# A change to a kernel

A Trainium2 kernel in Tile for eight cores. Each change is traced through the code before it is run; then its result is given, and at the end why.

## The inputs

From the reference program:

~~~python
kernel_name = 'mk_conv_attn_hybrid_d2_conv_nchw256_r4_ddac19'
~~~

The reference program's inputs, by name, type and shape, before any split over the cores:

~~~text
x: bfloat16 [4, 64, 56, 56]
L0_conv_w1c: bfloat16 [32, 64]
L0_conv_b1c: bfloat16 [32]
L0_conv_w2c: bfloat16 [32, 64]
L0_conv_b2c: bfloat16 [32]
L0_conv_w3c: bfloat16 [64, 64]
L0_conv_b3c: bfloat16 [64]
L0_conv_bn1_g: bfloat16 [32]
L0_conv_bn1_b: bfloat16 [32]
L0_conv_bn1_m: bfloat16 [32]
L0_conv_bn1_v: bfloat16 [32]
L0_conv_cw1: bfloat16 [32, 32]
L0_conv_bn2_g: bfloat16 [32]
L0_conv_bn2_b: bfloat16 [32]
L0_conv_bn2_m: bfloat16 [32]
L0_conv_bn2_v: bfloat16 [32]
L0_conv_cw2: bfloat16 [8, 32]
L0_conv_cw2_b: bfloat16 [8]
L1_attn_att_w: bfloat16 [192]
L1_attn_z_w: bfloat16 [64, 128]
L1_attn_z_b: bfloat16 [64]
L1_attn_r_w: bfloat16 [64, 128]
L1_attn_r_b: bfloat16 [64]
L1_attn_f_w: bfloat16 [64, 128]
L1_attn_f_b: bfloat16 [64]
L1_ffn_Wg: bfloat16 [64, 8]
L1_ffn_bg: bfloat16 [8]
L1_ffn_W1: bfloat16 [8, 64, 256]
L1_ffn_b1: bfloat16 [8, 256]
L1_ffn_W2: bfloat16 [8, 256, 64]
L1_ffn_b2: bfloat16 [8, 64]
~~~

## The kernel

This version passes the check below. Parts that the changes do not touch are left out, as marked.

~~~python
import contextlib
import numpy as np
import concourse.bass as bass
from concourse import mybir
AF = mybir.ActivationFunctionType
ALU = mybir.AluOpType
AX = mybir.AxisListType
BF = mybir.dt.bfloat16
HF = mybir.dt.float16
F32 = mybir.dt.float32
NODE = 128
SAFE_LIMIT = 75.0 ** 2 / 128
def input_shard_spec():
    return {"x": (("core_a", "core_b"), None, None, None)}
def _tables():
# ... lines 16 to 21 left out
    same = (g[:, None] == g[None, :]).astype(float) / 64
# ... lines 23 to 49 left out
    off = {n: i * 128 for i, n in enumerate(names)}
# ... lines 51 to 54 left out
def win(t, off, dims):
    a = t[:]
    return bass.AP(tensor=a.tensor, offset=a.offset + off, ap=[list(a.ap[0])] + [list(d) for d in dims])
def dram(t, off, dims):
    a = t[:]
    return bass.AP(tensor=a.tensor, offset=a.offset + off, ap=[list(d) for d in dims])
def _pair_sends(tc, cc, sem, src, dst):
    from concourse.libnrt import PhysicalAddress, get_dma_mask_from_physical, logical_to_physical_core_id
    from concourse.kernels.custom_comms.operand import DstId, remote_transfer
    inc = None
    for arm in tc.SwitchCoreId([mybir.EngineType.Pool], n=NODE):
        lg = arm.logical
        rank = lg % 8
        ps = logical_to_physical_core_id(lg, arm.node_id_4, trn_type="TRN2")
        pd = logical_to_physical_core_id(lg - rank + (rank ^ 1), arm.node_id_4, trn_type="TRN2")
        pa = PhysicalAddress.from_phys(pd)
        mask = get_dma_mask_from_physical(ps, pd)
        n = bin(mask).count("1")
        assert inc in (None, n)
        inc = n
# ... lines 75 to 86 stand in the diff
        V.tensor_copy(idb[:], C("ident"))
        one2 = SL.tile([2, 128], BF, name="one2")
        V.memset(one2[:], 1.0)
# ... lines 90 to 122 stand in the diff
                A.activation(pe[0:n, :], sc[0:n, 0:392], AF.Exp)
                mm(pa[:, 0:392], vsl[0:n, c, :], pe[0:n, :], start=c == 0, stop=c == 24)
            rd = SL.tile([64, 392], F32, name="rd_s")
            V.reciprocal(rd[:], pa[64:128, 0:392])
            V.tensor_tensor(slow[64 * h:64 * h + 64, 392 * b:392 * b + 392], pa[0:64, 0:392], rd[:], op=ALU.mult)
def kernel(tc, ins, outs):
    nc = tc.nc
    V, A, T, G, S = nc.vector, nc.scalar, nc.tensor, nc.gpsimd, nc.sync
    act = A.activation
    mm = T.matmul
    tt = V.tensor_tensor
    arr, off, mk = _tables()
# ... lines 135 to 138 left out
    st = contextlib.ExitStack()
    with st:
        P = st.enter_context(tc.sbuf_pool(name="sb", bufs=1))
        xs = P.tile([128, 34, 56], BF, name="xs")
        xi = x[0]
        ct = P.tile([128, arr.shape[1]], HF, name="ct")
# ... lines 145 to 149 left out
        S.dma_start(out=xs[0:64, 3:17, :], in_=xi[:, 0:14, :])
        A.dma_start(out=xs[64:128, 0:17, :], in_=xi[:, 25:42, :])
        G.dma_start(out=ct[:, 0:512], in_=tab[:, 0:512])
        S.dma_start(out=xs[0:64, 17:34, :], in_=xi[:, 14:31, :])
        A.dma_start(out=xs[64:128, 17:31, :], in_=xi[:, 42:56, :])
        for i, n in enumerate(("w1c", "w2c")):
            G.dma_start(out=wn[32 * i:32 * i + 32, :], in_=ins["L0_conv_" + n][:, :])
        G.dma_start(out=wn[64:128, :], in_=ins["L0_conv_w3c"][:, :])
        A.preload_act_table_set("natural_log_exp_and_others")
        S.dma_start(out=mkt[:], in_=tmk[bass.ds(pid, 1), :].rearrange("o p -> p o"))
        pn = ["bn1_g", "bn1_v", "bn2_g", "bn2_v", "bn1_b", "bn1_m", "bn2_b", "bn2_m", "b1c", "b2c"]
        for i, n in enumerate(pn):
            (G, S)[i % 2].dma_start(out=prow[i:i + 1, :], in_=dram(ins["L0_conv_" + n], 0, [[32, 1], [1, 32]]))
        S.dma_start(out=xs[0:64, 0:3, :], in_=xi[:, 3:0:-1, :])
        A.dma_start(out=xs[64:128, 31:34, :], in_=xi[:, 54:51:-1, :])
        A.dma_start(out=c1[:], in_=dram(ins["L0_conv_cw1"], 0, [[0, 4], [32, 32], [1, 32]]))
        G.dma_start(out=c2[:], in_=dram(ins["L0_conv_cw2"], 0, [[32, 8], [0, 4], [1, 32]]))
        S.dma_start(out=ct[:, 512:], in_=tab[:, 512:])
        def C(n, rows=slice(0, 128), w=128, o=0):
            return ct[rows, off[n] + o:off[n] + o + w]
        eps = P.tile([128, 1], F32, name="eps")
        V.memset(eps[:], 1e-5)
        t1 = P.tile([128, 2, 392], HF, name="t1")
        xta = P.tile([128, 2, 1568], HF, name="xta")
        pr2 = P.tile([128, 8], F32, name="pr2")
        conv = contextlib.ExitStack()
        CP = conv.enter_context(tc.sbuf_pool(name="conv", bufs=1))
# ... lines 177 to 191 left out
        S.dma_start(out=b3row[:], in_=dram(ins["L0_conv_b3c"], 0, [[64, 1], [1, 64]]))
        with tc.psum_pool(name="pp", bufs=1, reuse_waits="tile") as PP:
# ... lines 194 to 214 left out
            pg = PP.tile([128, 2], F32, name="pg")
# ... lines 216 to 251 left out
            pv = PP.tile([128, 2, 512], F32, name="pv")
# ... lines 253 to 305 left out
        S.dma_start(out=arow[:], in_=dram(ins["L1_attn_att_w"], 64, [[64, 1], [1, 128]]))
        wg = P.tile([64, 3, 2, 128], BF, name="wg")
        for i, n in enumerate(("z", "r", "f")):
            S.dma_start(out=wg[:, i, 1, :], in_=ins["L1_attn_%s_w" % n][:, :])
        w1s = P.tile([128, 8, 256], BF, name="w1s")
        w1v = ins["L1_ffn_W1"][:, :, :].rearrange("e d h -> d e h")
        S.dma_start(out=w1s[0:64, :, :], in_=w1v)
        S.dma_start(out=w1s[64:128, :, :], in_=w1v)
        w2s = P.tile([128, 8, 2, 64], BF, name="w2s")
        for cc_ in range(2):
            S.dma_start(out=w2s[:, :, cc_, :], in_=ins["L1_ffn_W2"][:, 128 * cc_:128 * cc_ + 128, :].rearrange("e h d -> h e d"))
        b1n = P.tile([16, 128], BF, name="b1n")
        S.dma_start(out=b1n[:], in_=ins["L1_ffn_b1"][:, :].rearrange("e (c h) -> (e c) h", c=2))
        b2s = P.tile([8, 64], BF, name="b2s")
        S.dma_start(out=b2s[:], in_=ins["L1_ffn_b2"][:, :])
        wgt = P.tile([128, 8], BF, name="wgt")
        for h in range(2):
            S.dma_start(out=wgt[64 * h:64 * h + 64, :], in_=ins["L1_ffn_Wg"][:, :])
        bgb = P.tile([98, 8], BF, name="bgb")
        S.dma_start(out=bgb[:], in_=dram(ins["L1_ffn_bg"], 0, [[0, 98], [1, 8]]))
        a2 = P.tile([1, 2, 64], F32, name="a2")
        ab_ = P.tile([1, 4], F32, name="ab_")
        unsafe_i = P.tile([1, 1], mybir.dt.int32, name="unsafe_i")
        slow = P.tile([128, 784], HF, name="slow")
        srow = P.tile([1, 128], F32, name="srow")
        sfe = P.tile([128, 1], F32, name="sfe")
        prs = P.tile([128, 2], F32, name="prs")
# ... lines 333 to 336 left out
        uv = u[:].rearrange("p (a b) -> p a b", b=56)
        x3f = x3p[:].rearrange("p s a b -> p (s a) b")
        G.tensor_copy(x3f[:, :, 0:3], x3f[:, :, 6:3:-1])
        G.tensor_copy(x3f[:, :, 59:62], x3f[:, :, 57:54:-1])
        x4f = x4[:].rearrange("p s a b -> p s (a b)")
        x3e = x3p[:].rearrange("p s a b -> p s (a b)")
        for kk in range(4):
            for g in range(4):
# ... lines 345 to 350 stand in the diff
        G.tensor_copy(identf[:], C("ident"))
        identb = CP.tile([128, 128], BF, name="identb")
        G.tensor_copy(identb[:], C("ident"))
        mxb = [CP.tile([128, 392], BF, name="mxb%d" % i) for i in range(2)]
        mx = [CP.tile([128, 392], F32, name="mx%d" % i) for i in range(2)]
        mxT = [CP.tile([98, 4, 32], F32, name="mxT%d" % i) for i in range(2)]
        for i in range(2):
            G.memset(mxb[i][64:128, :], 0.0)
# ... lines 359 to 365 stand in the diff
                    k = dy * 7 + slot[min(4 * j + kk, 6)]
                    mm(pl[32 * kk:32 * kk + 32, 0:392], w2bd[:], y2[:, k, :], start=True, stop=stop, skip_group_check=True)
            def sub(eng, o, n, src, dy):
                eng.tensor_tensor(o[:].rearrange("p k (a b) -> p k a b", b=56), uv.unsqueeze(1).to_broadcast([128, n, 7, 56]),
                                  win(src, dy * 62, [[2, n], [62, 7], [1, 56]]), op=ALU.subtract)
# ... lines 371 to 377 stand in the diff
                for i in range(4):
                    M[dy * 7 + i] = de[:, i, :]
            def diffs2(dy):
                do = dt_[dy]
                V.tensor_scalar(do[:], do[:], 0.0, None, op0=ALU.max)
                for i in range(4, 7):
                    M[dy * 7 + i] = do[:, i - 4, :]
            late = []
            def rowmax(blk, q):
                pl = P1.tile([128, 512], F32, name="plm")
                logits(pl, q, True)
                late.append((blk, q, pl))
            def rowmax2():
                for blk, q, pl in late:
# ... lines 392 to 394 left out
                    else:
                        tt(m[:], pl[:, 0:392], m[:], op=ALU.max)
                late.clear()
            def soft(dy):
                blk = int(dy >= NB)
                E = Es[dy] = WP.tile([128, 2, 392], HF, name="E", bufs=7)
                for j in range(2):
                    pl = PQ.tile([128, 512], F32, name="pl", bufs=2)
                    logits(pl, 2 * dy + j, False)
# ... lines 404 to 410 stand in the diff
                    (A if blk and g == 3 else S).dma_start(out=w[:, g].rearrange("p a b -> p (a b)"), in_=src)
            def prod(q):
                dy, j = quads[q]
                n = 128 - 32 * j
                pool = q in pool_q
                eng = G if pool else V
                pd = Pd[q] = WP.tile([128, 2, 1568], HF, name="pdg" if pool else "pd", bufs=2 if pool else 3)
                for s in range(2):
                    xin = win(x4, s * 34 * 62 + dy * 62 + 4 * j, [[62 * 7, 4], [62, 7], [1, 56]])[0:n]
                    win_ = Ws[dy][0:n, :, j, :].rearrange("p g (a b) -> p g a b", b=56)
                    eng.tensor_tensor(pd[0:n, s, :].rearrange("p (g a b) -> p g a b", g=4, b=56), win_, xin, op=ALU.mult)
            def accum(pacc, q, start, stop):
                n = 128 - 32 * quads[q][1]
                for s in range(2):
                    for g in range(4):
                        mm(pacc[32 * g:32 * g + 32, s, 0:392], C("selA", slice(0, n), 32), Pd[q][0:n, s, 392 * g:392 * g + 392],
                           start=start, stop=stop, skip_group_check=True)
            def summed(pS, dy, start, stop):
                for j in range(2):
                    n = 128 - 32 * j
                    for g in range(4):
                        mm(pS[32 * g:32 * g + 32, 0:392], C("selS", slice(0, n), 32, 32 * g), Es[dy][0:n, j, :],
                           start=start and j == 0, stop=stop and j == 1, skip_group_check=True)
            def guard():
                br2 = P.tile([5, 2, 64], BF, name="br2")
                G.tensor_copy(br2[:], brow[:].unsqueeze(1).to_broadcast([5, 2, 64]))
                pgd = PQ.tile([128, 512], F32, name="pgd", tag="pl", bufs=2)
                mm(pgd[:, 0:5], br2[:].rearrange("p a b -> p (a b)"), C("ident", slice(0, 5), 5), start=True, stop=True, skip_group_check=True)
                mm(pgd[:, 6:7], srow[:], onef[:], start=True, stop=True, skip_group_check=True)
                V.tensor_copy(pr2[:, 0:5], pgd[:, 0:5])
# ... lines 441 to 446 stand in the diff
                G.tensor_scalar(ab_[:, 1:2], ab_[:, 1:2], 64.0, None, op0=ALU.mult)
                G.tensor_tensor(ab_[:, 2:3], ab_[:, 0:1], ab_[:, 1:2], op=ALU.add)
                G.tensor_scalar(ab_[:, 3:4], ab_[:, 2:3], SAFE_LIMIT, None, op0=ALU.is_gt)
                G.tensor_copy(unsafe_i[:], ab_[:, 3:4])
                G.tensor_scalar(ab_[:, 3:4], ab_[:, 3:4], -1.0, 1.0, op0=ALU.mult, op1=ALU.add)
                G.tensor_copy(srow[:], ab_[:, 3:4].to_broadcast([1, 128]))
            def residual(P1):
# ... lines 454 to 479 left out
            ET = mybir.EngineType
            with tc.psum_pool(name="p1", bufs=2) as P1, tc.manual_schedule(engines={ET.PE, ET.Activation, ET.DVE}):
# ... lines 482 to 491 left out
                for k in range(0, 49, 2):
                    n = min(2, 49 - k)
                    py = P1.tile([128, 2, 512], F32, name="py")
# ... lines 495 to 507 left out
                        f()
                        m += 1
                    if ahead2 < 7 and k + 2 >= 7 * ahead2:
                        diffs2(ahead2)
                        ahead2 += 1
                    if ahead < 7 and k + 10 >= 7 * ahead:
                        diffs(ahead)
# ... lines 515 to 520 stand in the diff
                        f()
                rowmax2()
            with tc.psum_pool(name="p2", bufs=1) as P2, tc.manual_schedule(engines={ET.PE, ET.Activation, ET.DVE}):
                paccA = P2.tile([128, 2, 512], F32, name="paccA")
                prod(1)
                prod(0)
                mxh = urgent(combine1, 1)
# ... lines 528 to 535 left out
                prod(4)
                accum(paccA, 3, False, False)
                soft(6)
                prod(6)
                accum(paccA, 4, False, False)
                accum(paccA, 1, False, False)
                prod(7)
# ... lines 543 to 562 stand in the diff
                rS = WP.tile([128, 392], F32, name="rS", bufs=1)
# ... lines 564 to 573 stand in the diff
                    mm(paccB[:, s, 0:392], C("ident"), aA[:, s, :], start=False, stop=False, skip_group_check=True)
                prod(12)
# ... lines 576 to 655 stand in the diff
                nf = min(c1_, 24) - c0
# ... lines 657 to 675 stand in the diff
                n = 128 if gr[0] < 24 else 64
                if gr[0] == 0:
                    pac[qb] = PB.tile([128, 2, 512], F32, name="pacc2", tag="acc")
                pacc = pac[qb]
                for j, c in enumerate(gr):
                    for o in range(0, n, 64):
                        for m in range(2):
                            mm(pacc[64 * m:64 * m + 64, o // 64, 0:392], vt[o:o + 64, c, 64 * h + 64 * m:64 * h + 64 * m + 64], pe[o:o + 64, j, :],
                               start=c == 0, stop=c == 24 - o // 64, skip_group_check=True)
                if gr[0] == 24:
                    nu = slice(64 * h, 64 * h + 64)
                    de = slice(64 - 64 * h, 128 - 64 * h)
                    av = PX.tile([128, 392], F32, name="av", bufs=2)
                    V.tensor_copy(av[:], pacc[:, 0, 0:392])
                    tt(av[:], pacc[:, 1, 0:392], av[:], op=ALU.add)
# ... lines 691 to 806 stand in the diff
~~~

## The check

Each version is built for the chip and then run in the instruction-level simulator with its race detector on. The run must end, and the outputs must be finite and agree with the reference within bounds. A version can fail by a data race, a semaphore race, a deadlock, NaN or inf, wrong values, a read of memory that it has not written, or a refusal by the build. The simulator fills memory that was never written with NaN and refuses most reads of bytes that still belong to an earlier tile. Tile gives a tile its slot at its first write; tiles of one tag take their slots in the order in which the code first writes them, while other ready work may be reordered; a deadlock over slots is found when the kernel is built. The race detector takes semaphore waits and drains, with what follows from them, as order. Queue order serves between TensorE's matmuls and transposes, except in the row-tile case below; on another engine it does not order a compute instruction's write after an earlier compute instruction's read, whatever the distance. It also counts as data races, when nothing orders them, two engines on one PSUM bank and 32-partition quadrant, reads included; two matmuls from different row tiles of one tiling mode into one bank and quadrant; and two Pool instructions in which different Q7 cores both read or both write the same 16 partitions, the cores being counted from each operand's start partition. A wait on an engine's compute instruction covers its earlier compute instructions. Most reads of SBUF or PSUM bytes last written under another tensor's name are refused, padding included.

## Change 1, to the kernel above

~~~diff
--- before.py
+++ after.py
@@ -75,12 +75,12 @@
         cc.remote_dma_fused([remote_transfer(
             dst_ids=[DstId(rid=pa.rid, pnc=pa.pnc)], dma_engine_mask=mask, remote_sem=sem.sem, src=src, dst=dst)])
     return inc
-def _slow_attention(tc, xall, xta, pr2, C, slow):
+def _slow_attention(tc, PA, xall, xta, pr2, C, slow):
     nc = tc.nc
     V, A, T, G = nc.vector, nc.scalar, nc.tensor, nc.gpsimd
     mm = T.matmul
     chunks = [(128 * c, 128 if c < 24 else 64) for c in range(25)]
-    with tc.sbuf_pool(name="slw", bufs=1) as SL, tc.psum_pool(name="slp", bufs=1) as PL:
+    with tc.sbuf_pool(name="slw", bufs=1) as SL:
         qs = SL.tile([64, 1568], HF, name="qs")
         V.tensor_scalar(qs[:], xta[0:64, 0, :], pr2[0:64, 1:2], pr2[0:64, 0:1], op0=ALU.mult, op1=ALU.add)
         idb = SL.tile([128, 128], BF, name="idb")
@@ -90,33 +90,33 @@
         vsl = SL.tile([128, 25, 128], HF, name="vsl")
         V.memset(vsl[:, :, 64:128], 1.0)
         for c, (o, n) in enumerate(chunks):
-            pv = PL.tile([128, 64], HF, name="pv_s")
+            pv = PA.tile([128, 64], HF, name="pv_s", tag="sc")
             T.transpose(pv[0:n, :], xall[0:64, o:o + n], C("ident", slice(0, 64), 64))
             V.tensor_copy(vsl[0:n, c, 0:64], pv[0:n, :])
         for qb in range(4):
             h, b = divmod(qb, 2)
-            mm4 = SL.tile([98, 4, 2], F32, name="mm4")
+            mm4 = SL.tile([98, 4, 4], F32, name="mm4")
             nm = SL.tile([98, 4, 2], BF, name="nm")
             for t in range(4):
                 q0 = 392 * qb + 98 * t
-                for k in range(2):
-                    ps = PL.tile([98, 4, 512], F32, name="ps_s")
-                    for j in range(4):
-                        mm(ps[:, j, 0:392], qs[:, q0:q0 + 98], xall[0:64, 1568 * k + 392 * j:1568 * k + 392 * j + 392], start=True, stop=True)
-                    V.tensor_reduce(mm4[:, t, k:k + 1], ps[:, :, 0:392], axis=AX.XY, op=ALU.max)
+                for k in range(4):
+                    ps = PA.tile([98, 3, 512], F32, name="ps_s", tag="sc")
+                    for j in range(2):
+                        mm(ps[:, j, 0:392], qs[:, q0:q0 + 98], xall[0:64, 784 * k + 392 * j:784 * k + 392 * j + 392], start=True, stop=True)
+                    V.tensor_reduce(mm4[:, t, k:k + 1], ps[:, 0:2, 0:392], axis=AX.XY, op=ALU.max)
             m1 = SL.tile([98, 4, 1], F32, name="m1")
-            V.tensor_tensor(m1[:], mm4[:, :, 0:1], mm4[:, :, 1:2], op=ALU.max)
+            V.tensor_reduce(m1[:], mm4[:], axis=AX.X, op=ALU.max)
             V.tensor_scalar(m1[:], m1[:], -1.0, None, op0=ALU.mult)
             V.tensor_copy(nm[:, :, 0:1], m1[:])
             V.tensor_tensor(nm[:, :, 1:2], m1[:], nm[:, :, 0:1], op=ALU.subtract)
-            pn = PL.tile([2, 392], BF, name="pn_s")
+            pn = PA.tile([2, 392], BF, name="pn_s", tag="sc")
             for t in range(4):
                 T.transpose(pn[:, 98 * t:98 * t + 98], nm[:, t, :], idb[0:98, 0:98])
             nr = SL.tile([2, 392], BF, name="nr")
             V.tensor_copy(nr[:], pn[:])
-            pa = PL.tile([128, 512], F32, name="pa_s")
+            pa = PA.tile([128, 512], F32, name="pa_s", tag="sc")
+            sc = PA.tile([128, 512], F32, name="sc_s", tag="sc")
             for c, (o, n) in enumerate(chunks):
-                sc = PL.tile([128, 512], F32, name="sc_s")
                 mm(sc[0:n, 0:392], xall[0:64, o:o + n], qs[:, 392 * qb:392 * qb + 392], start=True, stop=False)
                 mm(sc[0:n, 0:392], one2[:, 0:n], nr[:], start=False, stop=True)
                 pe = SL.tile([128, 392], BF, name="pe_s")
@@ -345,6 +345,13 @@
                 n = 62 * (13 if g == 3 else 7)
                 o = kk if g == 0 else 0
                 S.dma_start(out=x4f[32 * kk:32 * kk + 32, :, 434 * g - kk + o:434 * g - kk + n], in_=x3e[32 * g:32 * g + 32, :, o:n])
+        wgT = P.tile([128, 3, 2, 64], BF, name="wgT")
+        b1T = P.tile([128, 16], F32, name="b1T")
+        vt = P.tile([128, 25, 192], HF, name="vt")
+        G.memset(vt[:, :, 64:128], 1.0)
+        for i in range(3):
+            G.tensor_copy(wg[:, i, 0, 0:64], wg[:, i, 1, 64:128])
+            G.tensor_copy(wg[:, i, 0, 64:128], wg[:, i, 1, 0:64])
         quads = [(dy, j) for dy in range(7) for j in range(2)]
         NB = 4
         identf = CP.tile([128, 128], F32, name="identf")
@@ -359,7 +366,7 @@
         slot = [0, 4, 1, 5, 2, 6, 3]
         with tc.sbuf_pool(name="wp", bufs=2) as WP, tc.psum_pool(name="pq", bufs=1) as PQ:
             M, Es, Ws, Pd = {}, {}, {}, {}
-            pool_q = (1, 5, 9)
+            pool_q = (1, 5, 9, 11)
             def logits(pl, q, stop):
                 dy, j = quads[q]
                 for kk in range(4):
@@ -371,7 +378,7 @@
             dt_ = {}
             def diffs(dy):
                 de = WP.tile([128, 4, 392], HF, name="de", bufs=3)
-                do = dt_[dy] = WP.tile([128, 3, 392], HF, name="do", bufs=3)
+                do = dt_[dy] = WP.tile([128, 3, 392], HF, name="do", bufs=2)
                 sub(V, de, 4, vp, dy)
                 V.tensor_scalar(de[:], de[:], 0.0, None, op0=ALU.max)
                 sub(G if dy in (1, 2, 3, 4, 5) else V, do, 3, vs, dy)
@@ -404,7 +411,7 @@
                     for kk in range(4):
                         mm(pl[32 * kk:32 * kk + 32, 0:392], C("negbc", w=32, o=32 * kk), mxb[blk][:], start=False, stop=True, skip_group_check=True)
                     act(E[:, j, :], pl[:, 0:392], AF.Exp)
-                w = Ws[dy] = WP.tile([128, 4, 2, 392], HF, name="w", bufs=6)
+                w = Ws[dy] = WP.tile([128, 4, 2, 392], HF, name="w", bufs=5)
                 st_ = E[:].ap[0][0]
                 for g in range(4):
                     src = bass.AP(tensor=E[:].tensor, offset=E[g:g + 1].offset, ap=[[4 * st_, 32], [0, 4], [1, 784]])
@@ -441,6 +448,15 @@
                 V.tensor_copy(sfe[:], pgd[:, 6:7])
                 G.tensor_scalar(pr2[:, 5:7], pr2[:, 3:5], 0.5, None, op0=ALU.mult)
                 G.tensor_scalar(prs[:], pr2[:, 0:2], sfe[:], None, op0=ALU.mult)
+            def wprep():
+                pgt = PQ.tile([128, 3, 2, 64], BF, name="pgt", tag="pl", bufs=2)
+                for i in range(3):
+                    for j in range(2):
+                        T.transpose(pgt[:, i, j, :], wg[:, i, j, :], identb[0:64, 0:64])
+                V.tensor_copy(wgT[:], pgt[:])
+                pb1 = PQ.tile([128, 16], BF, name="pb1", tag="pl", bufs=2)
+                T.transpose(pb1[:], b1n[:], identb[0:16, 0:16])
+                V.tensor_copy(b1T[:], pb1[:])
             def guard0():
                 V.tensor_reduce(ab_[:, 0:1], a2[:, 0, :], axis=AX.X, op=ALU.add)
                 V.tensor_reduce(ab_[:, 1:2], a2[:, 1, :], axis=AX.X, op=ALU.max)
@@ -515,6 +531,8 @@
                         ahead += 1
                     if k == 20:
                         guard()
+                    if k == 24:
+                        wprep()
                 for _, f in bg:
                     rowmax2()
                     if f:
@@ -543,20 +561,22 @@
                 accum(paccA, 6, False, False)
                 accum(paccA, 7, False, False)
                 prod(9)
+                prod(11)
                 pSA = P2.tile([128, 512], F32, name="pSA")
                 pSB = P2.tile([128, 512], F32, name="pSB")
                 paccB = P2.tile([128, 2, 512], F32, name="paccB")
-                for dy in range(NB):
-                    summed(pSA, dy, dy == 0, dy == NB - 1)
-                for dy in range(NB, 7):
-                    summed(pSB, dy, dy == NB, False)
                 pal = PQ.tile([128, 512], F32, name="pal", tag="pl", bufs=2)
                 mm(pal[:, 0:392], C("selS", slice(0, 64)), mxb[0][0:64, :], start=True, stop=False)
                 mm(pal[:, 0:392], C("nselS", slice(0, 64)), mxb[1][0:64, :], start=False, stop=True)
                 al = WP.tile([128, 392], HF, name="al", bufs=1)
                 act(al[:], pal[:, 0:392], AF.Exp)
+                for dy in range(NB):
+                    summed(pSA, dy, dy == 0, dy == NB - 1)
                 prod(8)
+                for dy in range(NB, 7):
+                    summed(pSB, dy, dy == NB, False)
                 accum(paccB, 8, True, False)
+                prod(10)
                 sA = WP.tile([128, 392], HF, name="sA", bufs=1)
                 tt(sA[:], pSA[:, 0:392], al[:], op=ALU.mult)
                 mm(pSB[:, 0:392], C("ident"), sA[:], start=False, stop=True, skip_group_check=True)
@@ -564,10 +584,7 @@
                 act(rS[:], pSB[:, 0:392], AF.Ln)
                 act(rS[:], rS[:], AF.Exp, scale=-1.0)
                 accum(paccA, 5, False, True)
-                prod(10)
                 accum(paccB, 10, False, False)
-                prod(11)
-                accum(paccB, 11, False, False)
                 aA = WP.tile([128, 2, 392], HF, name="aA", bufs=1)
                 tt(aA[:], paccA[:, :, 0:392], al[:].unsqueeze(1).to_broadcast([128, 2, 392]), op=ALU.mult)
                 for s in range(2):
@@ -576,80 +593,76 @@
                 accum(paccB, 12, False, False)
                 accum(paccB, 9, False, False)
                 prod(13)
+                accum(paccB, 11, False, False)
                 accum(paccB, 13, False, True)
                 tn = WP.tile([128, 2, 392], HF, name="tn", bufs=1)
                 tt(tn[:], paccB[:, :, 0:392], rS[:].unsqueeze(1).to_broadcast([128, 2, 392]), op=ALU.mult)
                 tt(t1[:], tn[:], xres[:], op=ALU.add)
         conv.close()
         AT = st.enter_context(tc.sbuf_pool(name="att", bufs=1))
-        t1b = AT.tile([128, 784], HF, name="t1b")
-        with tc.psum_pool(name="p3", bufs=1) as P3:
-            pc_ = P3.tile([128, 2, 512], F32, name="pc_")
-            for so in range(2):
-                for si in range(2):
-                    mm(pc_[:, so, 0:392], C("Csame" if so == si else "Cdiff"), t1[:, si, :], start=si == 0, stop=si == 1)
-            sq = AT.tile([128, 2, 392], BF, name="sq")
-            act(sq[:], pc_[:, :, 0:392], AF.Square)
-            pvar = P3.tile([128, 512], F32, name="pvar")
-            for s in range(2):
-                mm(pvar[:, 0:392], C("J32"), sq[:, s, :], start=s == 0, stop=s == 1)
-            rs = AT.tile([128, 392], F32, name="rs")
-            act(rs[:], pvar[:, 0:392], AF.Ln, bias=eps[:])
-            act(rs[:], rs[:], AF.Exp, scale=-0.5)
-            xn = AT.tile([128, 2, 392], HF, name="xn")
-            tt(xn[:], pc_[:, :, 0:392], rs[:].unsqueeze(1).to_broadcast([128, 2, 392]), op=ALU.mult)
-            prl = P3.tile([128, 4, 512], F32, name="prl")
-            for s in range(2):
-                for g in range(4):
-                    mm(prl[:, g, 0:392], C("R%d" % s, slice(32 * g, 32 * g + 32)), xn[32 * g:32 * g + 32, s, :],
-                       start=s == 0, stop=s == 1, skip_group_check=True)
-            xo = xta[:, 0, :].rearrange("p (g n) -> p g n", g=4)
-            act(xo[:, 0:2, :], prl[:, 0:2, 0:392], AF.Copy)
-            V.tensor_copy(xo[:, 2:4, :], prl[:, 2:4, 0:392])
+        ET = mybir.EngineType
+        sq = AT.tile([128, 2, 2, 196], BF, name="sq")
+        rs = AT.tile([128, 2, 196], F32, name="rs")
+        xn = AT.tile([128, 2, 2, 196], HF, name="xn")
+        t1b = [AT.tile([128, 392], HF, name="t1b%d" % b) for b in range(2)]
+        with tc.psum_pool(name="p3", bufs=2, reuse_waits="tile") as P3:
+            for f in range(2):
+                fs = slice(196 * f, 196 * f + 196)
+                pc_ = P3.tile([128, 2, 256], F32, name="pc_")
+                for so in range(2):
+                    for si in range(2):
+                        mm(pc_[:, so, 0:196], C("Csame" if so == si else "Cdiff"), t1[:, si, fs], start=si == 0, stop=si == 1)
+                act(sq[:, f], pc_[:, :, 0:196], AF.Square)
+                pvar = P3.tile([128, 512], F32, name="pvar")
+                for s in range(2):
+                    mm(pvar[:, 0:196], C("J32"), sq[:, f, s, :], start=s == 0, stop=s == 1)
+                act(rs[:, f, :], pvar[:, 0:196], AF.Ln, bias=eps[:])
+                act(rs[:, f, :], rs[:, f, :], AF.Exp, scale=-0.5)
+                tt(xn[:, f], pc_[:, :, 0:196], rs[:, f, :].unsqueeze(1).to_broadcast([128, 2, 196]), op=ALU.mult)
+                xo = xta[:, 0, :].rearrange("p (g n) -> p g n", g=4)
+                for k in range(2):
+                    prl = P3.tile([128, 2, 512], F32, name="prl%d" % k, bufs=1)
+                    for s in range(2):
+                        for g in (2 * k, 2 * k + 1):
+                            mm(prl[:, g % 2, 0:196], C("R%d" % s, slice(32 * g, 32 * g + 32)), xn[32 * g:32 * g + 32, f, s, :],
+                               start=s == 0, stop=s == 1, skip_group_check=True)
+                    if k:
+                        V.tensor_copy(xo[:, 2 * k:2 * k + 2, fs], prl[:, :, 0:196])
+                    else:
+                        act(xo[:, 2 * k:2 * k + 2, fs], prl[:, :, 0:196], AF.Copy)
+        A.preload_act_table_set("exp_and_others")
         with tc.collective(replica_groups=[list(range(8))], shared_outs=[xta[:, 1, :]], sems=1, stream="pair") as cc:
             inc = _pair_sends(tc, cc, cc.sems[0], xta[:, 0, :], xta[:, 1, :])
             cc.wait_inc(cc.sems[0], inc, acquire=[xta[:, 1, :]])
         qt = AT.tile([128, 1568], HF, name="qt")
-        V.tensor_scalar(qt[:], xta[:, 0, :], prs[:, 1:2], prs[:, 0:1], op0=ALU.mult, op1=ALU.add)
-        xh = AT.tile([128, 784], HF, name="xh")
-        cat = AT.tile([128, 2, 784], HF, name="cat")
-        for h in range(2):
-            a = 64 * h
-            b = 64 * (1 - h)
-            G.tensor_copy(xh[a:a + 64, :], xta[a:a + 64, 0, 784 * h:784 * h + 784])
-            G.tensor_copy(cat[b:b + 64, h, :], xta[b:b + 64, 0, 784 * h:784 * h + 784])
-        for i in range(3):
-            G.tensor_copy(wg[:, i, 0, 0:64], wg[:, i, 1, 64:128])
-            G.tensor_copy(wg[:, i, 0, 64:128], wg[:, i, 1, 0:64])
-        vt = AT.tile([128, 25, 192], HF, name="vt")
-        G.memset(vt[:, :, 64:128], 1.0)
-        wgT = AT.tile([128, 3, 2, 64], BF, name="wgT")
-        b1T = AT.tile([128, 16], F32, name="b1T")
-        identb2 = AT.tile([128, 128], BF, name="identb2")
-        G.tensor_copy(identb2[:], C("ident"))
+        for k in (0, 2, 1, 3):
+            V.tensor_scalar(qt[:, 392 * k:392 * k + 392], xta[:, 0, 392 * k:392 * k + 392], prs[:, 1:2], prs[:, 0:1], op0=ALU.mult, op1=ALU.add)
+        tl = lambda n, shape, dt: [AT.tile(shape, dt, name=n + str(b)) for b in range(2)]
+        xh = tl("xh", [128, 392], HF)
+        cat = tl("cat", [128, 2, 392], HF)
+        for b in range(2):
+            for h in range(2):
+                src = 784 * h + 392 * b
+                G.tensor_copy(xh[b][64 * h:64 * h + 64, :], xta[64 * h:64 * h + 64, 0, src:src + 392])
+                o = 64 * (1 - h)
+                G.tensor_copy(cat[b][o:o + 64, h, :], xta[o:o + 64, 0, src:src + 392])
+        zrf = tl("zrf", [128, 3, 392], HF)
+        ab = tl("ab", [128, 2, 392], HF)
+        cen = tl("cen", [128, 392], HF)
+        sq2 = tl("sq2", [128, 392], BF)
+        xn2 = tl("xn2", [128, 392], HF)
+        wrow = tl("wrow", [8, 2, 392], HF)
+        wbe = tl("wbe", [128, 8, 2, 392], HF)
+        gat = AT.tile([128, 2, 8, 392], BF, name="gat")
+        ot = AT.tile([128, 2, 392], BF, name="ot")
         xall = xta[:].rearrange("p a b -> p (a b)")
-        unsafe = nc.values_load(unsafe_i[0:1, 0:1], min_val=0, max_val=1)
-        with tc.If(unsafe > 0):
-            _slow_attention(tc, xall, xta, pr2, C, slow)
-        with tc.psum_pool(name="pa", bufs=2) as PA, tc.psum_pool(name="pb_", bufs=1) as PB, tc.sbuf_pool(name="pp_", bufs=3) as PX:
-            pgt = PB.tile([128, 3, 2, 64], BF, name="pgt", tag="acc")
-            for i in range(3):
-                for j in range(2):
-                    T.transpose(pgt[:, i, j, :], wg[:, i, j, :], identb2[0:64, 0:64])
-            V.tensor_copy(wgT[:], pgt[:])
-            pb1 = PB.tile([128, 16], BF, name="pb1", tag="acc")
-            T.transpose(pb1[:], b1n[:], identb2[0:16, 0:16])
-            V.tensor_copy(b1T[:], pb1[:])
-            ptb = PA.tile([128, 3, 512], F32, name="ptb", tag="sc")
-            for h in range(2):
-                for gg in range(2):
-                    g = 2 * h + gg
-                    for s in range(2):
-                        mm(ptb[64 * h:64 * h + 64, gg, 0:392], C("R%d" % s, slice(32 * g, 32 * g + 32), 64),
-                           t1[32 * g:32 * g + 32, s, :], start=s == 0, stop=s == 1, skip_group_check=True)
-            V.tensor_copy(t1b[:].rearrange("p (g n) -> p g n", g=2), ptb[:, 0:2, 0:392])
-            for c0, c1_ in ((0, 12), (12, 25)):
-                pvt = PA.tile([128, 13, 64], HF, name="pvt", tag="sc")
+        with tc.psum_pool(name="pa", bufs=2) as PA, tc.psum_pool(name="pb_", bufs=1) as PB, tc.sbuf_pool(name="pp_", bufs=3) as PX, \
+                tc.collective(replica_groups=[list(range(8))], shared_outs=[gat[:]], sems=2, stream="gather") as cc, \
+                tc.manual_schedule(engines={ET.PE, ET.Activation}):
+            def slot(shape, dt=F32):
+                return PA.tile(shape, dt, name="sc", tag="sc")
+            def values(c0, c1_):
+                pvt = slot([128, 13, 64], HF)
                 for c in range(c0, c1_):
                     n = 128 if c < 24 else 64
                     T.transpose(pvt[0:n, c - c0, :], xall[0:64, 128 * c:128 * c + n], C("ident", slice(0, 64), 64))
@@ -657,19 +670,25 @@
                 o = win(vt, c0 * 192, [[192, nf], [128, 2], [1, 64]])
                 V.tensor_scalar(o, pvt[:, 0:nf, :].unsqueeze(2).to_broadcast([128, nf, 2, 64]), sfe[:], None, op0=ALU.mult)
                 if c1_ == 25:
-                    V.tensor_scalar(vt[0:64, 24, 0:64], pvt[0:64, 12, :], sfe[0:64, :], None, op0=ALU.mult)
-                    V.tensor_scalar(vt[0:64, 24, 128:192], pvt[0:64, 12, :], sfe[0:64, :], None, op0=ALU.mult)
+                    V.tensor_scalar(win(vt, 24 * 192, [[128, 2], [1, 64]])[0:64], pvt[0:64, 24 - c0, :].unsqueeze(1).to_broadcast([64, 2, 64]),
+                                    sfe[0:64, :], None, op0=ALU.mult)
             groups = [[3 * i, 3 * i + 1, 3 * i + 2] for i in range(8)] + [[24]]
             steps = [(qb, gr) for qb in (0, 2, 1, 3) for gr in groups]
             scs, pac = {}, {}
             def scores(i):
                 qb, gr = steps[i]
-                scs[i] = sc = PA.tile([128, 3, 512], F32, name="sc", tag="sc")
+                scs[i] = sc = slot([128, 3, 512])
                 n = 128 if gr[0] < 24 else 64
                 for j, c in enumerate(gr):
                     rr = slice(64 * (c % 2), 64 * (c % 2) + 64)
                     for o in range(0, n, 64):
                         mm(sc[o:o + 64, j, 0:392], xall[rr, 128 * c + o:128 * c + o + 64], qt[rr, 392 * qb:392 * qb + 392], start=True, stop=True)
+            def probs(i):
+                qb, gr = steps[i]
+                n = 128 if gr[0] < 24 else 64
+                pe = PX.tile([128, 3, 392], BF, name="pe")
+                act(pe[0:n, 0:len(gr), :], scs.pop(i)[0:n, 0:len(gr), 0:392], AF.Exp)
+                return pe
             def attend(i, pe):
                 qb, gr = steps[i]
                 h, b = divmod(qb, 2)
@@ -691,116 +710,186 @@
                     rd = PX.tile([128, 392], F32, name="rd", bufs=2)
                     V.reciprocal(rd[nu, :], av[de, :])
                     tt(rd[nu, :], av[nu, :], rd[nu, :], op=ALU.mult)
-                    tt(cat[nu, h, 392 * b:392 * b + 392], rd[nu, :], slow[nu, 392 * b:392 * b + 392], op=ALU.add)
-            scores(0)
-            scores(1)
-            for i, (qb, gr) in enumerate(steps):
-                n = 128 if gr[0] < 24 else 64
-                pe = PX.tile([128, 3, 392], BF, name="pe")
-                act(pe[0:n, 0:len(gr), :], scs.pop(i)[0:n, 0:len(gr), 0:392], AF.Exp)
-                if i + 2 < len(steps):
-                    scores(i + 2)
-                attend(i, pe)
-        FT = st.enter_context(tc.sbuf_pool(name="ffn", bufs=1))
-        xn2 = FT.tile([128, 784], HF, name="xn2")
-        zrf = FT.tile([128, 3, 784], HF, name="zrf")
-        ab = FT.tile([128, 2, 784], HF, name="ab")
-        wrow = FT.tile([8, 1568], HF, name="wrow")
-        wbe = FT.tile([128, 8, 2, 784], HF, name="wbe")
-        with tc.psum_pool(name="pz", bufs=1) as PZ:
-            for b in range(2):
-                sl = slice(392 * b, 392 * b + 392)
-                pz = PZ.tile([128, 3, 512], F32, name="pz")
+                    tt(cat[b][nu, h, :], rd[nu, :], slow[nu, 392 * b:392 * b + 392], op=ALU.add)
+            def terms(b):
+                return [("1", t1b[b][:]), ("h", xh[b][:]), ("h", zrf[b][:, 0, :]), ("h", ab[b][:, 0, :]), ("h", ab[b][:, 1, :])]
+            def gates(b):
+                pz = slot([128, 3, 512])
                 for i in range(3):
                     for h in range(2):
-                        mm(pz[64 * h:64 * h + 64, i, 0:392], wgT[:, i, h, :], cat[:, h, sl], start=True, stop=True)
-                act(zrf[:, 0, sl], pz[:, 0, 0:392], AF.Tanh, bias=pr2[:, 2:3])
+                        mm(pz[64 * h:64 * h + 64, i, 0:392], wgT[:, i, h, :], cat[b][:, h, :], start=True, stop=True)
+                yield
+                act(zrf[b][:, 0, :], pz[:, 0, 0:392], AF.Tanh, bias=pr2[:, 2:3])
                 for i in (1, 2):
-                    act(zrf[:, i, sl], pz[:, i, 0:392], AF.Tanh, bias=pr2[:, 4 + i:5 + i], scale=0.5)
-                tt(ab[:, 0, sl], zrf[:, 1, sl], xh[:, sl], op=ALU.mult)
-                tt(ab[:, 1, sl], zrf[:, 2, sl], zrf[:, 0, sl], op=ALU.mult)
-            pc2 = PZ.tile([128, 2, 512], F32, name="pc2")
-            terms = lambda sl: [("1", t1b[:, sl]), ("h", xh[:, sl]), ("h", zrf[:, 0, sl]), ("h", ab[:, 0, sl]), ("h", ab[:, 1, sl])]
+                    act(zrf[b][:, i, :], pz[:, i, 0:392], AF.Tanh, bias=pr2[:, 4 + i:5 + i], scale=0.5)
+                tt(ab[b][:, 0, :], zrf[b][:, 1, :], xh[b][:], op=ALU.mult)
+                tt(ab[b][:, 1, :], zrf[b][:, 2, :], zrf[b][:, 0, :], op=ALU.mult)
+            def center(b):
+                pc2 = slot([128, 3, 512])
+                for i, (w, a) in enumerate(terms(b)):
+                    mm(pc2[:, 0, 0:392], C("C2" if w == "1" else "C2h"), a, start=i == 0, stop=i == 4)
+                yield
+                act(sq2[b][:], pc2[:, 0, 0:392], AF.Square)
+                V.tensor_copy(cen[b][:], pc2[:, 0, 0:392])
+            route_ = {}
+            def route(b):
+                pg = slot([98, 3, 512])
+                onesh = win(ct, off["J64"], [[64, 2]])
+                for c in range(4):
+                    mm(pg[:, 0, 2 * c:2 * c + 2], sq2[b][:, 98 * c:98 * c + 98], onesh, start=True, stop=True, skip_group_check=True)
+                for c in range(4):
+                    for h in range(2):
+                        mm(pg[:, 1 + h, 8 * c:8 * c + 8], cen[b][64 * h:64 * h + 64, 98 * c:98 * c + 98], wgt[64 * h:64 * h + 64, :], start=True, stop=True, skip_group_check=True)
+                yield
+                nw = lambda n, s=[98, 8], dt=F32: PX.tile(s, dt, name=n, bufs=1)
+                ve, yi, ta = nw("ve"), nw("yi", dt=mybir.dt.int32), nw("ta")
+                V.tensor_scalar(ve[:], pg[:, 0, 0:8], 1e-5, None, op0=ALU.add)
+                V.tensor_scalar(yi[:], ve[:].bitcast(mybir.dt.int32), 1, None, op0=ALU.logical_shift_right)
+                V.tensor_scalar(yi[:], yi[:], -1, 0x5f3759df, op0=ALU.mult, op1=ALU.add)
+                y = yi[:].bitcast(F32)
+                for it in range(3):
+                    tt(ta[:], y, y, op=ALU.mult)
+                    tt(ta[:], ta[:], ve[:], op=ALU.mult)
+                    V.tensor_scalar(ta[:], ta[:], -0.5, 1.5, op0=ALU.mult, op1=ALU.add)
+                    yn = nw("yn%d" % it)
+                    tt(yn[:], y, ta[:], op=ALU.mult)
+                    y = yn[:]
+                rb = nw("rb", [98, 8, 64], HF)
+                V.tensor_copy(rb[:], y.unsqueeze(2).to_broadcast([98, 8, 64]))
+                route_[b] = rb
+                lg = nw("lg", [98, 4, 2, 8])
+                y4 = y.rearrange("p (c h) -> p c h", h=2)
+                for h in range(2):
+                    tt(lg[:, :, h, :], pg[:, 1 + h, 0:32].rearrange("p (c e) -> p c e", e=8), y4[:, :, h:h + 1].to_broadcast([98, 4, 8]), op=ALU.mult)
+                lgf = lg[:].rearrange("p c h e -> p (c h) e")
+                tt(lgf, lgf, bgb[:].unsqueeze(1).to_broadcast([98, 8, 8]), op=ALU.add)
+                s8 = nw("s8", [98, 8, 8])
+                for i in range(8):
+                    V.max(s8[:, i, :], lgf[:, i, :])
+                dd = nw("dd", [98, 8, 1])
+                tt(dd[:], s8[:, :, 0:1], s8[:, :, 1:2], op=ALU.subtract)
+                bc = lambda a: a.to_broadcast([98, 8, 8])
+                ge, se = nw("ge", [98, 8, 8]), nw("se", [98, 8, 8])
+                tt(ge[:], lgf, bc(s8[:, :, 0:1]), op=ALU.is_ge)
+                tt(se[:], lgf, bc(s8[:, :, 1:2]), op=ALU.is_ge)
+                route_[b] = rb, nw, dd, ge, se, bc
+            def route2(b):
+                rb, nw, dd, ge, se, bc = route_[b]
+                yield
+                th = nw("th", [98, 8, 1])
+                act(th[:], dd[:], AF.Tanh, scale=0.5)
+                w2_ = nw("w2_", [98, 8, 1])
+                V.tensor_scalar(w2_[:], th[:], -0.5, 0.5, op0=ALU.mult, op1=ALU.add)
+                tt(ge[:], ge[:], bc(th[:]), op=ALU.mult)
+                tt(ge[:], ge[:], bc(w2_[:]), op=ALU.add)
+                wd = nw("wd", [98, 8, 8], HF)
+                tt(wd[:], ge[:], se[:], op=ALU.mult)
+                route_[b] = (rb, wd)
+            def spread(b):
+                rb = route_[b][0]
+                pr_ = slot([128, 3, 512])
+                rbf = rb[:].rearrange("p (c h) n -> p c (h n)", h=2)
+                for c in range(4):
+                    mm(pr_[:, 0, 98 * c:98 * c + 98], rbf[:, c, :], C("ident", slice(0, 98), 98), start=True, stop=True, skip_group_check=True)
+                yield
+                tt(xn2[b][:], cen[b][:], pr_[:, 0, 0:392], op=ALU.mult)
+            def weights(b):
+                rb, wd = route_[b]
+                pw_ = slot([8, 2, 1024], HF)
+                for h in range(2):
+                    for c in range(4):
+                        T.transpose(pw_[:, h, 98 * c:98 * c + 98], wd[:, 2 * c + h, :], C("ident", slice(0, 98), 98))
+                yield
+                V.tensor_copy(wrow[b][:], pw_[:, :, 0:392])
+                ps_ = wrow[b][:].ap[0][0]
+                for e in range(8):
+                    src = bass.AP(tensor=wrow[b][:].tensor, offset=wrow[b][e:e + 1].offset, ap=[[ps_, 1], [0, 128], [1, 784]])
+                    S.dma_start(out=wbe[b][:, e].rearrange("p h n -> p (h n)"), in_=src)
+            phs, hws, pos = {}, {}, {}
+            ffn = [(b, e, c) for b in range(2) for e in range(8) for c in range(2)]
+            def ffn_in(i):
+                b, e, c = ffn[i]
+                phs[i] = ph = slot([128, 2, 512])
+                for h in range(2):
+                    for o in (0, 64):
+                        mm(ph[o:o + 64, h, 0:392], w1s[64 * h:64 * h + 64, e, 128 * c + o:128 * c + o + 64], xn2[b][64 * h:64 * h + 64, :], start=True, stop=True)
+            def ffn_act(i):
+                b, e, c = ffn[i]
+                hg = PX.tile([128, 2, 392], HF, name="hg", bufs=6)
+                act(hg[:], phs.pop(i)[:, :, 0:392], AF.Gelu, bias=b1T[:, 2 * e + c:2 * e + c + 1])
+                hw = hws[i] = PX.tile([128, 2, 392], HF, name="hw", bufs=6)
+                tt(hw[:], hg[:], wbe[b][:, e, :, :], op=ALU.mult)
+            def ffn_out(i):
+                b, e, c = ffn[i]
+                if e + c == 0:
+                    pos[b] = PB.tile([128, 2, 512], F32, name="po", tag="acc")
+                po = pos[b]
+                hw = hws.pop(i)
+                for h in range(2):
+                    for o in (0, 64):
+                        mm(po[64 * h:64 * h + 64, o // 64, 0:392], w2s[o:o + 64, e, c, :], hw[o:o + 64, h, :],
+                           start=e + c == 0, stop=e == 7 and c == 1 and o == 64, skip_group_check=True)
+                if e == 6 and c == 1:
+                    for w, a in terms(b):
+                        mm(po[:, 0, 0:392], C("ident" if w == "1" else "identh"), a, start=False, stop=False, skip_group_check=True)
+                    for h in range(2):
+                        mm(po[64 * h:64 * h + 64, 0, 0:392], b2s[:], wrow[b][:, h, :], start=False, stop=False, skip_group_check=True)
+                if e == 7 and c == 1:
+                    oa = PX.tile([128, 392], F32, name="oa", bufs=1)
+                    V.tensor_copy(oa[:], po[:, 0, 0:392])
+                    tt(ot[:, b, :], po[:, 1, 0:392], oa[:], op=ALU.add)
+                    inc = cc.remote_dma_broadcast_einops(gat[:, b], ot[:, b, :], remote_sem=cc.sems[b], repeat="R p f -> S p R f")
+                    cc.wait_inc(cc.sems[b], inc, acquire=[gat[:, b]])
+                    for r in range(8):
+                        o = outs[0][r // 2].rearrange("c (q n) w -> c q (n w)", q=4)
+                        o = o[:, 2 * (r % 2):2 * (r % 2) + 2, 392 * b:392 * b + 392].transpose([1, 0, 2])
+                        S.dma_start(out=o, in_=gat[:, b, r, :])
+            def attn(i):
+                scores(i)
+                yield
+                pe = probs(i)
+                yield
+                attend(i, pe)
+            def expert(i):
+                ffn_in(i)
+                yield
+                ffn_act(i)
+                yield
+                if i % 16 >= 2:
+                    ffn_out(i - 2)
+                if i % 16 == 15:
+                    ffn_out(i - 1)
+                    ffn_out(i)
+            def run(items):
+                n = len(items)
+                for j in range(-2, n):
+                    if j >= 0:
+                        next(items[j], None)
+                    if j + 2 < n:
+                        next(items[j + 2])
+                    if j >= 0:
+                        next(items[j], None)
+            values(0, 12)
+            run([attn(i) for i in range(4)])
+            unsafe = nc.values_load(unsafe_i[0:1, 0:1], min_val=0, max_val=1)
+            with tc.If(unsafe > 0):
+                _slow_attention(tc, PA, xall, xta, pr2, C, slow)
+            ptb = slot([128, 3, 512])
+            for h in range(2):
+                for b in range(2):
+                    g = 2 * h + b
+                    for s in range(2):
+                        mm(ptb[64 * h:64 * h + 64, b, 0:392], C("R%d" % s, slice(32 * g, 32 * g + 32), 64),
+                           t1[32 * g:32 * g + 32, s, :], start=s == 0, stop=s == 1, skip_group_check=True)
             for b in range(2):
-                sl = slice(392 * b, 392 * b + 392)
-                for i, (w, a) in enumerate(terms(sl)):
-                    mm(pc2[:, b, 0:392], C("C2" if w == "1" else "C2h"), a, start=i == 0, stop=i == 4)
-            sq2 = FT.tile([128, 2, 392], BF, name="sq2")
-            act(sq2[:], pc2[:, :, 0:392], AF.Square)
-            pv2 = PZ.tile([128, 2, 512], F32, name="pv2")
-            for b in range(2):
-                mm(pv2[:, b, 0:392], C("J64"), sq2[:, b, :], start=True, stop=True)
-            rs2 = FT.tile([128, 2, 392], F32, name="rs2")
-            act(rs2[:], pv2[:, :, 0:392], AF.Ln, bias=eps[:])
-            act(rs2[:], rs2[:], AF.Exp, scale=-0.5)
-            tt(xn2[:].rearrange("p (b n) -> p b n", b=2), pc2[:, :, 0:392], rs2[:], op=ALU.mult)
-        with tc.psum_pool(name="pg_", bufs=1) as PG:
-            pgl = PG.tile([98, 2, 512], F32, name="pgl")
-            for c in range(8):
-                for h in range(2):
-                    mm(pgl[:, h, 8 * c:8 * c + 8], xn2[64 * h:64 * h + 64, 98 * c:98 * c + 98], wgt[64 * h:64 * h + 64, :], start=True, stop=True)
-            lg = FT.tile([98, 2, 8, 8], F32, name="lg")
-            tt(lg[:], pgl[:, :, 0:64].rearrange("p h (c e) -> p h c e", e=8), win(bgb, 0, [[0, 2], [0, 8], [1, 8]]), op=ALU.add)
-            lgf = lg[:].rearrange("p h c e -> p (h c) e")
-            s8 = FT.tile([98, 16, 8], F32, name="s8")
-            for i in range(16):
-                V.max(s8[:, i, :], lgf[:, i, :])
-            dd = FT.tile([98, 16, 1], F32, name="dd")
-            tt(dd[:], s8[:, :, 0:1], s8[:, :, 1:2], op=ALU.subtract)
-            th = FT.tile([98, 16, 1], F32, name="th")
-            act(th[:], dd[:], AF.Tanh, scale=0.5)
-            w2_ = FT.tile([98, 16, 1], F32, name="w2_")
-            V.tensor_scalar(w2_[:], th[:], -0.5, 0.5, op0=ALU.mult, op1=ALU.add)
-            ge = FT.tile([98, 16, 8], F32, name="ge")
-            se = FT.tile([98, 16, 8], F32, name="se")
-            bc = lambda a: a.to_broadcast([98, 16, 8])
-            tt(ge[:], lgf, bc(s8[:, :, 0:1]), op=ALU.is_ge)
-            tt(se[:], lgf, bc(s8[:, :, 1:2]), op=ALU.is_ge)
-            tt(ge[:], ge[:], bc(th[:]), op=ALU.mult)
-            tt(ge[:], ge[:], bc(w2_[:]), op=ALU.add)
-            wd = FT.tile([98, 16, 8], HF, name="wd")
-            tt(wd[:], ge[:], se[:], op=ALU.mult)
-            pwt = PG.tile([128, 98], HF, name="pwt")
-            T.transpose(pwt[:], wd[:].rearrange("p a b -> p (a b)"), C("ident", slice(0, 98), 98))
-            wT = FT.tile([128, 98], HF, name="wT")
-            V.tensor_copy(wT[:], pwt[:])
-            for c in range(16):
-                (S, A)[c % 2].dma_start(out=wrow[:, 98 * c:98 * c + 98], in_=wT[8 * c:8 * c + 8, :])
-            for e in range(8):
-                S.dma_start(out=wbe[:, e].rearrange("p h n -> p (h n)"), in_=wrow[e:e + 1, :].partition_broadcast(128) if False else
-                            bass.AP(tensor=wrow[:].tensor, offset=wrow[e:e + 1, :].offset, ap=[[wrow[:].ap[0][0], 1], [0, 128], [1, 1568]]))
-        gat = FT.tile([128, 2, 8, 392], BF, name="gat")
-        ot = FT.tile([128, 2, 392], BF, name="ot")
-        with tc.psum_pool(name="pf", bufs=3) as PF, tc.psum_pool(name="po", bufs=1) as PO, tc.sbuf_pool(name="hx", bufs=8) as HX, \
-                tc.collective(replica_groups=[list(range(8))], shared_outs=[gat[:]], sems=2, stream="gather") as cc:
-            for b in range(2):
-                po = PO.tile([128, 2, 512], F32, name="po")
-                sl = slice(392 * b, 392 * b + 392)
-                for i, (w, a) in enumerate(terms(sl)):
-                    mm(po[:, 0, 0:392], C("ident" if w == "1" else "identh"), a, start=i == 0, stop=False, skip_group_check=True)
-                for h in range(2):
-                    mm(po[64 * h:64 * h + 64, 0, 0:392], b2s[:], wrow[:, 784 * h + 392 * b:784 * h + 392 * b + 392], start=False, stop=False, skip_group_check=True)
-                for e in range(8):
-                    for c in range(2):
-                        ph = PF.tile([128, 2, 512], F32, name="ph")
-                        for h in range(2):
-                            for o in (0, 64):
-                                mm(ph[o:o + 64, h, 0:392], w1s[64 * h:64 * h + 64, e, 128 * c + o:128 * c + o + 64], xn2[64 * h:64 * h + 64, sl], start=True, stop=True)
-                        hg = HX.tile([128, 2, 392], HF, name="hg")
-                        act(hg[:], ph[:, :, 0:392], AF.Gelu, bias=b1T[:, 2 * e + c:2 * e + c + 1])
-                        hw = HX.tile([128, 2, 392], HF, name="hw", bufs=3)
-                        tt(hw[:], hg[:], wbe[:, e, :, sl], op=ALU.mult)
-                        last = e == 7 and c == 1
-                        for h in range(2):
-                            for o in (0, 64):
-                                mm(po[64 * h:64 * h + 64, o // 64, 0:392], w2s[o:o + 64, e, c, :], hw[o:o + 64, h, :],
-                                   start=o == 64 and e == 0 and c == 0, stop=last, skip_group_check=True)
-                oa = HX.tile([128, 392], F32, name="oa", bufs=1)
-                V.tensor_copy(oa[:], po[:, 0, 0:392])
-                tt(ot[:, b, :], po[:, 1, 0:392], oa[:], op=ALU.add)
-                inc = cc.remote_dma_broadcast_einops(gat[:, b], ot[:, b, :], remote_sem=cc.sems[b], repeat="R p f -> S p R f")
-                cc.wait_inc(cc.sems[b], inc, acquire=[gat[:, b]])
-                for r in range(8):
-                    o = outs[0][r // 2].rearrange("c (q n) w -> c q (n w)", q=4)
-                    o = o[:, 2 * (r % 2):2 * (r % 2) + 2, 392 * b:392 * b + 392].transpose([1, 0, 2])
-                    (S, A)[r % 2].dma_start(out=o, in_=gat[:, b, r, :])
+                V.tensor_copy(t1b[b][:], ptb[:, b, 0:392])
+            values(12, 25)
+            items = [attn(i) for i in range(4, 36)]
+            for f, p in ((gates, 19), (center, 22), (route, 25), (spread, 30), (route2, 32), (weights, 35)):
+                items.insert(p, f(0))
+            run(items)
+            A.preload_act_table_set("gelu_and_others")
+            items = [expert(i) for i in range(32)]
+            for f, p in ((gates, 4), (center, 7), (route, 10), (spread, 14), (route2, 16), (weights, 19)):
+                items.insert(p, f(1))
+            run(items)
~~~

### Trace

1. Hunks in order.
 - `_slow_attention` takes `PA`. Its PSUM tiles use tag "sc", `ps_s` shrinks to `[98, 3, 512]` and `mm4` grows to four columns.
 - `wgT`, `b1T` and `vt` move to `P`, with the `wg` half swaps done earlier.
 - `pool_q` gains 11, `do` drops to 2 bufs and `w` to 5.
 - `wprep` uses PQ tag "pl" and is called at `k == 24`.
 - The p2 order changes for `pal`, `prod(10)`, `prod(11)` and the accums.
 - The p3 pool is halved by `f`.
 - Attention, routing and FFN become generators under one "sc"/"acc" PSUM pair, with the `If` inside the collective and `manual_schedule`.

2. Slow path slots. "sc" has two slots of three banks.
 `pv_s`, `ps_s` and `pn_s` are each read before the next but one is written. Then `sc_s` is first written, then `pa_s`, and both are held through the 25 chunks.
 For qb=1, `ps_s` needs a slot: `pa` ends with `V.tensor_tensor(slow[...], pa[0:64, 0:392], rd[:], ...)`, and `sc` ends with the last Exp. Nothing else wants a slot meanwhile.
 `mm4[:, t, k:k + 1]` fills k=0..3, and 4×784 = 3136 keys are covered. All 16 columns are written before `V.tensor_reduce(m1[:], mm4[:], axis=AX.X, ...)`.

3. `do` with 2 bufs under a manual DVE order. Does `diffs(6)` stall the engine that must free it?
 `k + 10 >= 42` is first met at k=32, and `sub(G if dy in (1, 2, 3, 4, 5) else V, ...)` puts dy=6 on V. The slot belongs to `do(4)`, whose readers are M[32..34], so DVE stops until the PE reads M[34] in iteration 34.
 M[34] itself was finished by `diffs2(4)` at k=26. `py` has two slots, so the k=34 tile needs the k=30 one. The eviction lines are left out, but an eviction of k=30 in iteration 30 or 32 precedes the stall.
 dy=5 is issued at k=26 and waits on M[27], in the same iteration. It is on G anyway. No cycle shows in the printed lines.

4. `w` with 5 bufs. `soft(6)` needs two releases: dy=0 (prods 0, 1) and dy=1 (prods 2, 3).
 `prod(1)` and `prod(0)` open p2. `accum(paccA, 3, ...)` stands before `soft(6)`, so prod 3 is earlier. The line for prod 2 is among those left out.
 Blocks dy≥4 need `mxb[1]`, and `combine1` comes after prods 0 and 1. For its slot of `w` the ACT-queue DMA for g=3 therefore waits at most on earlier DVE and Pool work.

5. "pdg" with 2 bufs now serves 1, 5, 9, 11. Tile 9 takes 1's slot, whose accum is already issued. Tile 11 takes 5's slot, freed by `accum(paccA, 5, False, True)`.
 On the PE, before that accum, stand `pal`, the sums, `accum(paccB, 8, ...)` and the `sA` matmul, and none of them needs 11. `accum(paccB, 11, ...)` follows. The V tag "pd" (3): 10 takes 6's slot, 12 takes 7's, 13 takes 8's, all accumulated earlier on the PE. That closes.

6. `wprep`: `identb` and `b1n` exist before it. `wg[:, i, 0, :]` is filled by the two Pool copies. The outputs are bf16 like the inputs, with counts 64 and 16, both even. Two "pl" slots are taken and read at once by `V.tensor_copy`.

7. p3: `pc_` [128,2,256] fp32 is one bank, ×2; `pvar` one, ×2; `prl0` and `prl1` two each. Total 8 banks.
 Group so=1 starts in the bank of so=0 after that group is complete, so the cleared bits harm nothing. In `prl`, each g has its own bank (`g % 2`), so row tiles never share one.

8. Name check: `slot` was the list `[0, 4, 1, 5, 2, 6, 3]`, used by `logits`. `def slot` rebinds it in the same function, but every `logits` call has run by then.

9. Attention order. `run` does stage 2 of j, stage 1 of j+2, stage 3 of j. Slot j is read only in stage 2, so j+2 finds it free.
 First run: steps 0..3 use c 0..11, covered by `values(0, 12)`. Steps 4 on follow `values(12, 25)`, where `24 - c0` is 12 in a 13-wide tile.
 During the `If`, `pac[0]` sits in PB, which the slow path does not touch, and both "sc" slots are free to drain. `slow` is read in step 8, after the `If`.

10. Insertions, first list. `gates(0)` is item 19; step 17, the end of qb=2, is item 13, so both `cat[0]` halves are written.
 `center` item 22 starts at j=20, after gates' stage 2 at 19. `route` 25 starts at 23, after 22. `spread` 30 starts at 28, when `route_[0]` is the 6-tuple, and index 0 is `rb`.
 `route2` unpacks at j=30 and rebinds at 32. `weights` 35 unpacks the pair at 33.
 Second list: weights is item 19 with stage 2 at j=19. Expert 16 is item 22, starting at j=20 with its `hw` multiply at 22, so `wbe[1]` is written in order.

11. Routing values. `win(ct, off["J64"], [[64, 2]])` picks columns 0 and 64, giving one mean per half, stored at 2c+h; `y4`, `lgf` and `wd[:, 2 * c + h, :]` use the same order.
 Is the integer rsqrt exact enough? Multiply and add run in fp32 on numbers near 1.6e9, an error of about a hundred units of mantissa. That changes the seed by around 1e-5, and three Newton rounds remove it. The shift is exact, as the Trainium skill's page on DVE scalar operands and raw-bit mode says of logical shifts.
 In `pg`, h uses bank 1+h, so row tiles 0 and 64 stay apart. Each TT has one PSUM input.

12. FFN accumulator. `start=e + c == 0` for both banks and both quadrant halves, then the terms at e=6 add into bank 0 with bits set on all four quadrants.
 `stop=e == 7 and c == 1 and o == 64` never closes bank 0. Does that matter? The Trainium skill's PSUM page says `last_mm` has no observable effect and that a synchronised read of a partial sum is allowed, and `skip_group_check=True` is set.
 Row tiles: o=0 writes bank 0, o=64 bank 1. All 16 `hw` tiles per b are consumed: i-2 each time, then 14 and 15. `hw` keeps at most three or four of 6.
 `pos[0]` waits for `pac[3]`'s two DVE reads, and `pos[1]` for `oa` and `ot`.

13. Space. In the conv phase P gains 9600+768+64 bytes while `do` and `w` give back 2368+6272, a net 1792. The total rests on left-out tiles and cannot be formed. PSUM at the end is 6+2 = 8 banks.

14. Weighing: no certain fault was met. What remains open is the small SBUF growth, the `If` inside collective and manual scheduling, and the unseen `py` eviction beside `do`. The riskiest new access is the DVE write of `do(6)` over `do(4)`, closed by M[34] being ready from `diffs2(4)` and read by the PE without later DVE work. The forecast is a pass.

Verdict before the run: it passes the check (chance of passing: 68 in 100).

### Result

The version passed the check.

## Why change 1 passed

A near version deadlocked:

~~~text
concourse.bass_interp.DeadlockException: Deadlock detected!
Tile sc_2787 (needed by I-2788, InstMatmult from kernel.py::720) is waiting for a slot of tag 'sc' (without tag= or offset=, a tile's tag is its name) of pool 'pa' (bufs=2); all of that tag's slots are held by sc_2747, sc_2768.
If the tiles on a line above must be live at the same time, raise bufs= for their tag or give some of them another tag.
Core 0, ins I-2789, InstMatmult from kernel.py::720 deadlocked waiting for instruction I-2788, InstMatmult from kernel.py::720 to start in instruction I-2789
[cut]
~~~

From that version to this one (the hunks that bear on the fault; 6 others are left out):

~~~diff
--- before.py
+++ after.py
@@ -719,4 +719,5 @@
                     for h in range(2):
                         mm(pz[64 * h:64 * h + 64, i, 0:392], wgT[:, i, h, :], cat[b][:, h, :], start=True, stop=True)
+                yield
                 act(zrf[b][:, 0, :], pz[:, 0, 0:392], AF.Tanh, bias=pr2[:, 2:3])
                 for i in (1, 2):
@@ -836,12 +845,31 @@
                         o = o[:, 2 * (r % 2):2 * (r % 2) + 2, 392 * b:392 * b + 392].transpose([1, 0, 2])
                         S.dma_start(out=o, in_=gat[:, b, r, :])
+            def attn(i):
+                scores(i)
+                yield
+                pe = probs(i)
+                yield
+                attend(i, pe)
+            def expert(i):
+                ffn_in(i)
+                yield
+                ffn_act(i)
+                yield
+                if i % 16 >= 2:
+                    ffn_out(i - 2)
+                if i % 16 == 15:
+                    ffn_out(i - 1)
+                    ffn_out(i)
+            def run(items):
+                n = len(items)
+                for j in range(-2, n):
+                    if j >= 0:
+                        next(items[j], None)
+                    if j + 2 < n:
+                        next(items[j + 2])
+                    if j >= 0:
+                        next(items[j], None)
             values(0, 12)
-            scores(0)
-            scores(1)
-            for i in range(4):
-                pe = probs(i)
-                if i < 2:
-                    scores(i + 2)
-                attend(i, pe)
+            run([attn(i) for i in range(4)])
             unsafe = nc.values_load(unsafe_i[0:1, 0:1], min_val=0, max_val=1)
             with tc.If(unsafe > 0):
@@ -857,27 +885,11 @@
                 V.tensor_copy(t1b[b][:], ptb[:, b, 0:392])
             values(12, 25)
-            scores(4)
-            scores(5)
-            side = {22: gates, 25: center, 27: route, 31: spread, 32: weights}
-            n = len(steps)
-            for i in range(4, n):
-                pe = probs(i)
-                if i + 2 < n:
-                    scores(i + 2)
-                attend(i, pe)
-                if i in side:
-                    side[i](0)
+            items = [attn(i) for i in range(4, 36)]
+            for f, p in ((gates, 19), (center, 22), (route, 25), (spread, 30), (route2, 32), (weights, 35)):
+                items.insert(p, f(0))
+            run(items)
             A.preload_act_table_set("gelu_and_others")
-            ffn_in(0)
-            ffn_in(1)
-            side = {5: gates, 8: center, 9: route, 12: spread, 13: weights}
-            for i in range(32):
-                ffn_act(i)
-                if i + 2 < 32:
-                    ffn_in(i + 2)
-                if i in side:
-                    side[i](1)
-                if i >= 2:
-                    ffn_out(i - 2)
-            ffn_out(30)
-            ffn_out(31)
+            items = [expert(i) for i in range(32)]
+            for f, p in ((gates, 4), (center, 7), (route, 10), (spread, 14), (route2, 16), (weights, 19)):
+                items.insert(p, f(1))
+            run(items)
~~~

The easiest break was the two-slot tag "sc", shared by the scores and the side work. In the near version the loop ran `probs(i)`, `scores(i + 2)`, `attend(i, pe)`, then `side[i](0)`. After i = 22 the slots hold, likely as sc_2747 and sc_2768, the scores of 23 and 24, neither yet read by an Exp.

`gates` took a third tile, sc_2787. Line 720 is `mm(pz[64 * h:64 * h + 64, i, 0:392], ...)`, as the hunk header counts it. `manual_schedule` covers PE and Activation. There the Tanh of `gates` stood before the Exp of 23, the Tanh needs the matmul, and the matmul needs the slot that this Exp frees: a cycle, found while Tile builds.

In the passing version `run` calls `next(items[j], None)` before `next(items[j + 2])`, and `gates` has a `yield` between its matmuls and its Tanh. When item 19 takes a slot at j = 17, the reader of item 17 is already emitted. Its Tanh comes at j = 19, after the reader of item 18. Every slot's reader thus precedes the next claim.

The rule is from the message (a tile waits while all its tag's slots are held) and from the code's order.

On a chip. No chip run of this version is shown, and a pass in the simulator leaves that open.

The trace in hindsight. Step 9 decided it: "Slot j is read only in stage 2, so j+2 finds it free", with step 10 placing the side generators. Recounted, items 19, 22, 25, 30, 32 and 35, the 1792 bytes and the banks of step 7 all agree.

Step 14 ranked `do(6)` over `do(4)` as riskiest, while the near run shows the "sc" order was the place that broke.

Steps 3, 4 and 13 rested in part on left-out lines (the `py` eviction, prod 2, the space total). The pass settles, for the simulator, that these build and run and that the `If` inside the collective builds.

To carry over. When work that takes a tile of a shared two-slot tag is inserted into a manually ordered pipeline, check that the instruction freeing the slot comes earlier on its engine than any instruction waiting on the new tile.
